# A change to a kernel

A Trainium2 kernel in raw Bass. Each change is traced through the code before it is run; then its result is given, and at the end why.

## The inputs

From the reference program:

~~~python
kernel_name = 'mk_gnn_preln_d2_gnn_r8_2c0e8a'
~~~

The reference program's inputs, by name, type and shape:

~~~text
x: float32 [3750, 256]
src: int32 [63750]
dst: int32 [63750]
edge_type_8: int32 [63750]
L0_gnn_conv_weights: float32 [8, 4, 256, 64]
L0_gnn_attn_l: float32 [8, 4, 64]
L0_gnn_attn_r: float32 [8, 4, 64]
L0_gnn_h_bias: float32 [256]
L1_gnn_W_in: float32 [256, 256]
L1_gnn_b_in: float32 [256]
L1_gnn_W_agg: float32 [3, 256, 256]
L1_gnn_W_self: float32 [3, 256, 256]
L1_gnn_b_hid: float32 [3, 256]
L1_gnn_W_out: float32 [256, 256]
L1_gnn_b_out: float32 [256]
~~~

## The kernel

This version passes the check below. Parts that the changes do not touch are left out, as marked.

~~~python
import concourse.bass as bass
from concourse import mybir
from collections import namedtuple
from contextlib import ExitStack, nullcontext
FP32 = mybir.dt.float32
BF16 = mybir.dt.bfloat16
F16 = mybir.dt.float16
I16 = mybir.dt.int16
I32 = mybir.dt.int32
ALU = mybir.AluOpType
ACT = mybir.ActivationFunctionType
AX = mybir.AxisListType
P = 128
N, E, F, R, H, D = 3750, 63750, 256, 8, 4, 64
# ... lines 15 to 22 left out
U, G = 12, 3
QT = 4
NQT = U // QT
UH = U * H
TB = U * G
# ... lines 28 to 33 left out
NS = T // U
PADSRC = NBLK * P
FE = F + H
RW = FE
# ... lines 38 to 40 left out
WK, CQ = 16, 512
NQ = P // WK
NREAL = -(-N // WK)
# ... lines 44 to 61 left out
class Chain:
    def __init__(self, eng, sem, before=0):
        self.eng, self.sem, self.before, self.n = eng, sem, before, 0
    def link(self, ins):
        ins.then_inc(self.sem, 1)
        self.n += 1
        self.eng.wait_ge(self.sem, self.before + self.n)
def gnn_kernel(nc, x, src, dst, etype, conv_w, attn_l, attn_r, h_bias, w_in, b_in, w_agg, w_self,
               b_hid, w_out, b_out, out):
    ctx = ExitStack()
    with ctx:
# ... lines 73 to 81 left out
        def sem(name):
            names[name] = names.get(name, 0) + 1
            s = nc.alloc_semaphore(f"{name}_{names[name]}")
            phase_sems.append(s)
            return s
# ... lines 87 to 113 left out
        PS = ctx.enter_context(nc.psum_tensor("PS", [P, 8, 512], FP32))
# ... lines 115 to 121 left out
        nodebase, nodeid, dsel = sb("nodebase", [P, NS]), sb("nodeid", [P, NS]), sb("dsel", [P, NS])
# ... lines 123 to 125 left out
        iota_w = sb("iota_w", [P, P])
# ... lines 127 to 169 left out
        built = Build(*[nc.alloc_semaphore(a) for a in ("pair_free", "pair_ready", "window_evicted")])
# ... lines 171 to 175 left out
        def shift_codes(dve, b):
            first, many = FIRST_W[b], BLOCK_W[b]
            dve.wait_ge(s_cl[b % 4], loaded(b))
            dve.wait_ge(built.pair, first * DEPTH + 1)
# ... lines 180 to 183 left out
        def window_dve(dve, w, k):
            dve.wait_ge(built.free, w * DEPTH + DEPTH)
            for j in range(DEPTH):
                s = (w * DEPTH + j) % RING
                dve.tensor_scalar(code[:, s, :], iota_c[:, 0:P], rel[:, k, j:j + 1], None, ALU.is_equal)
                dve.tensor_scalar(other[:, s, :], iota_c[:, :], pairs_in[:, w, j, 1:2], None, ALU.is_equal
                                  ).then_inc(built.pair, 1)
        def window_pe(pe, w):
            wait_past(pe, built.evicted, w + 1 - len(BBS))
            for j in range(DEPTH):
                s = (w * DEPTH + j) % RING
                pe.wait_ge(built.pair, w * DEPTH + (j + 2))
                pe.matmul(PS[:, BBS[w % len(BBS)], :], code[:, s, :], other[:, s, :], start=(j == 0), stop=(j == DEPTH - 1)
                          ).then_inc(built.free, 1)
        def window_act(act, w):
            act.wait_ge(built.free, w * DEPTH + (DEPTH + RING))
            wait_past(act, s_stored[w % KEPT_W], w // KEPT_W * 16)
            act.activation(counts[:, w % KEPT_W, :], PS[:, BBS[w % len(BBS)], :], ACT.Copy).then_inc(built.evicted, 1)
        def window_sp(sp, w):
            sp.wait_ge(built.evicted, w + 1)
# ... lines 204 to 219 left out
        s_io, s_c = sem("iotas"), sem("consts")
# ... lines 221 to 230 left out
        s_pad, s_rl, s_cv = sem("pads_set"), sem("rows_loaded"), sem("rows_converted")
        s_tail = sem("tails_set")
# ... lines 233 to 293 left out
        def tile_ends(flag=None):
            s_fc, s_tp, s_br = sem("ends_picked"), sem("ends_turned"), sem("ends_rowed")
# ... lines 296 to 317 left out
        s_k, s_ks = sem("check_steps"), sem("check_sum")
# ... lines 319 to 356 left out
        def sort_edges(flag, key_array, other_array):
# ... lines 358 to 367 left out
            s_z, s_l, s_e, s_a, s_pk, s_pp, s_pi, s_cp, s_is, s_sd, s_rl, s_rd = [sem(a) for a in (
# ... lines 369 to 372 left out
            with nc.Block() as block:
                @block.sync
                def _(sp):
                    with when(sp, flag):
# ... lines 377 to 384 left out
                        rows = rec_tab.rearrange("(t j) a -> t (j a)", j=P)
# ... lines 386 to 412 left out
                def _(dve):
                    with when(dve, flag):
# ... lines 415 to 458 left out
                        def pick(i, first=False):
                            for s in range(4):
                                if not first:
                                    dve.wait_ge(s_sc[s], i * 16)
                                dve.tensor_copy(idx4[:, s:s + 1], pos_i[:, bass.ds(i * 4 + s, 1)]).then_inc(s_cp, 1)
# ... lines 464 to 483 left out
        def tile_tables(c0, c1, flag=None):
            nc_ = c1 - c0
            cut_at = (c1 - c0) * P
            s_f, s_tt, s_te, s_mk, s_ms, s_bb, s_pa = (
                sem("rows_made"), sem("rows_turned"), sem("tiles_made"), sem("masks_made"), sem("masks_stored"),
                sem("base_spread"), sem("pairs_packed"))
# ... lines 490 to 493 left out
            with nc.Block() as block:
                @block.vector
                def _(dve):
                    with when(dve, flag):
# ... lines 498 to 516 left out
                        for i, to in enumerate((typ_t, dstloc, fidx_i, code_t, col_t)):
# ... lines 518 to 523 left out
                            while at < c1 * P:
# ... lines 525 to 534 left out
                                e.link(dve.tensor_tensor(
                                    to[:, at:end].rearrange("p (s u) -> p s u", s=many),
                                    got[:, at - c0 * P:end - c0 * P].rearrange("p (s u) -> p s u", s=many),
                                    nodebase[:, sub:sub + many].unsqueeze(2).to_broadcast(
# ... lines 539 to 552 left out
                def _(pool):
                    with when(pool, flag):
# ... lines 555 to 557 left out
                        c.link(pool.tensor_scalar(k, cut(key), BIG, None, ALU.mult))
                        c.link(pool.memset(m[:, :, 0, 0:1], 0.0))
                        c.link(pool.tensor_tensor(m[:, :, 0, 1:P], k[:, :, 0:P - 1], k[:, :, 1:P], ALU.subtract))
                        c.link(pool.tensor_tensor(m[:, :, 1, :], k[:, :, 0:1].to_broadcast([P, nc_, P]), k, ALU.subtract))
                        c.link(pool.tensor_tensor(m[:, :, 2, :], k, k[:, :, P - 1:P].to_broadcast([P, nc_, P]),
# ... lines 563 to 586 left out
        s_w, s_wc, s_ws, s_ri, s_rw, s_xz = (sem("window_steps"), sem("windows_counted"), sem("window_sums"),
                                             sem("row_masks"), sem("row_masks_stored"), sem("x_zeroed"))
# ... lines 589 to 601 left out
        with nc.Block() as block:
            @block.vector
            def _(dve):
                dve.memset(x_all[:, NBLK - 1:32, :], 0.0).then_inc(s_xz, 1)
                c = Chain(dve, s_w)
                starts = win_f[:, 0:NTW].unsqueeze(1).to_broadcast([P, CT, NTW])
                first = small[:, 51:51 + CT]
                c.link(dve.tensor_scalar(ends, key[:, :, GRAIN - 1:P:GRAIN], float(NQ), None, ALU.mult))
                for g in range(PARTS_T):
                    c.link(dve.tensor_tensor(ended[:, g, :, :], ends[:, :, g:g + 1].to_broadcast([P, CT, NTW]), starts,
                                             ALU.is_lt))
                c.link(dve.tensor_scalar(first, key[:, :, 0], float(NQ), -float(P), ALU.mult, ALU.add))
                c.link(dve.tensor_tensor(begun, first.unsqueeze(2).to_broadcast([P, CT, NTW]), starts, ALU.is_lt))
# ... lines 615 to 618 left out
                while at < T - DUP:
                    size = min(512, T - DUP - at)
                    c.link(dve.tensor_tensor(same_t[:, 0:size], base_r[0:1, at + DUP:at + DUP + size],
                                             base_r[0:1, at:at + size], ALU.is_equal))
# ... lines 623 to 629 left out
                c.link(dve.scalar_tensor_tensor(small[0:1, 29:30], small[0:1, 30:31], small[0:1, 26:27],
                                                small[0:1, 29:30], ALU.mult, ALU.add))
# ... lines 632 to 636 left out
                c.link(dve.tensor_scalar(edge0, PS[0:1, 7, 0:NTW], float(GRAIN), None, ALU.mult))
                c.link(dve.tensor_scalar(small[0:1, 35:36], small[0:1, 27:28], float(P), None, ALU.mult))
# ... lines 639 to 655 left out
                c.link(dve.tensor_scalar(small[0:1, 36:36 + NC - 1], iota_w[0:1, 1:NC], float(CW), None, ALU.mult))
                c.link(dve.tensor_tensor(
                    below, row.unsqueeze(1).to_broadcast([1, NC - 1, spots]),
                    small[0:1, 36:36 + NC - 1].unsqueeze(2).to_broadcast([1, NC - 1, spots]), ALU.is_lt))
# ... lines 660 to 681 left out
            def _(pool):
# ... lines 683 to 688 left out
                c.link(pool.tensor_scalar(csx[:, :, 1:U + 1], csx[:, :, 1:U + 1], BIG, None, ALU.mult))
                c.link(pool.memset(csx[:, :, 0:1], -BIG))
                c.link(pool.tensor_tensor(cbx[:, :, 0:U - 1], base3[:, :, 0:U - 1], base3[:, :, 1:U], ALU.subtract))
                c.link(pool.tensor_scalar(cbx[:, :, 0:U - 1], cbx[:, :, 0:U - 1], BIG, None, ALU.mult))
# ... lines 693 to 696 left out
                c.link(pool.tensor_scalar(cnx, cnx, BIG, None, ALU.mult))
            @block.sync
            def _(sp):
# ... lines 700 to 704 left out
                for buf, v in ((hb_b, h_bias), (bout_b, b_out)):
                    sp.dma_start(buf[:, :], v.rearrange("(o n) -> o n", o=1).to_broadcast([P, F])).then_inc(s_ld, 16)
# ... lines 707 to 712 left out
                for a, n in ((csx, U + 1), (cbx, U), (cnx, U)):
                    for h in range(H):
                        sp.dma_start(rm_tab[:, at:at + n].unsqueeze(0), a).then_inc(s_rw, 16)
                        at += n
                sp.wait_ge(s_rw, 16 * 3 * H)
# ... lines 718 to 720 left out
        def ln_stats(dve, rows, c, slot, stats_done, var_ready):
            for b in range(4):
                dve.bn_stats(stats[:, slot, b, :], rows(b)).then_inc(stats_done, 1)
# ... lines 724 to 727 left out
        def ln_finish(dve, rows, c, slot, std_done, rstd_done, hn_ready, to):
# ... lines 729 to 731 left out
            for b in range(4):
                dve.tensor_scalar(to[:, b, :], rows(b), mv[:, slot, b, 0:1], rstd[:, slot, b:b + 1],
                                  ALU.subtract, ALU.mult).then_inc(hn_ready, 1)
        s_bs, s_vr, s_sd, s_rs, s_hn, s_tp, s_ht, s_el, s_ee, s_et = [sem(x) for x in (
            "stats_done", "var_ready", "std_done", "rstd_done", "hn_ready", "hn_turned", "ht_ready",
            "el_ready", "el_kept", "el_stored")]
        s_pr, s_pp = sem("products"), sem("pool_products")
        with nc.Block() as block:
            @block.vector
            def _(dve):
                def x_rows(c):
                    return lambda b: x_all[:, bass.ds(c * 4 + b, 1), :].rearrange("p o f -> p (o f)")
                def keep(c, slot):
                    dve.wait_ge(s_el, c + 1)
                    dve.tensor_scalar(elr[:, bass.ds(c * 4, 4), :, :],
                                      PS[:, 4 + slot, 0:256].rearrange("p (b i n) -> p b i n", b=4, i=2),
                                      0.0, None, ALU.add).then_inc(s_ee, 1)
                def step(c, slot, first, last):
# ... lines 750 to 753 left out
                    ln_finish(dve, x_rows(c), c, slot, s_sd, s_rs, s_hn, hN[:, slot, :, :])
# ... lines 755 to 758 left out
                for i in range(2):
                    c.link(dve.tensor_tensor(prod[0], wc[:, 0, :], attn[i], ALU.mult))
                    for k in range(K2):
                        if k == 1:
                            dve.wait_ge(s_pp, i + 1)
                        c.link(dve.tensor_reduce(wlr[:, k, i * RH:(i + 1) * RH],
                                                 prod[k].rearrange("p (c d) -> p c d", d=D), AX.X, ALU.add))
# ... lines 766 to 771 left out
            def _(pool):
                pool.wait_ge(s_at, 16 * (K2 * R + 2))
                for i in range(2):
                    if i == 1:
                        pool.wait_ge(s_pr, 3)
                    pool.tensor_tensor(prod[1], wc[:, 1, :], attn[i], ALU.mult).then_inc(s_pp, 1)
            @block.scalar
            def _(act):
# ... lines 780 to 782 left out
                def step(c, slot, first, last):
# ... lines 784 to 791 left out
                    act.activation(hT[:, :, bass.ds(c * CW, CW)], banks, ACT.Relu).then_inc(s_ht, 1)
# ... lines 793 to 819 left out
            def _(sp):
                sp.wait_ge(s_ld, 16 * 4)
                def store(c, slot, first, last):
                    blocks = min(4, NBLK + 1 - 4 * c) if isinstance(c, int) else 4
                    sp.wait_ge(s_ee, c + 1)
                    sp.dma_start(er_tab[bass.ds(c * CW, blocks * P), :].rearrange("(b p) n -> p b n", p=P),
                                 elr[:, bass.ds(c * 4, blocks), 1, :]).then_inc(s_et, 16)
# ... lines 827 to 835 left out
        ring = work[:, 0:TB * RW].rearrange("p (s f) -> p s f", s=TB)
        onehot = stg[:, 0:U * P].rearrange("p (s n) -> p s n", s=U)
        onehotT = stg[:, U * P:2 * U * P]
        dst_b = stg[:, 3072:3072 + U * P // 2].bitcast(I16)
# ... lines 840 to 842 left out
        fout = stg[:, 7936:7936 + 2 * 2 * FE].rearrange("p (s r f) -> p s r f", s=2, r=2)
# ... lines 844 to 856 left out
        tsel = sb("tsel", [P, U, R, H])
        sc = sb("sc", [P, UH])
        mk = sb("mk", [UH, MW])
        fw, bw, top, shifted = [sb(a, [UH, P]) for a in ("fw", "bw", "top", "shifted")]
        cd = sb("cd", [UH, 2])
        rm = sb("rm", [1, RM])
        cs_row, cb_row, cn_row = (rm[:, 0:H * (U + 1)], rm[:, H * (U + 1):H * (2 * U + 1)], rm[:, H * (2 * U + 1):RM])
        a_row, p_row = [sb(a, [1, H * (U + 1)]) for a in ("a_row", "p_row")]
        q_row, c_row, d_row = [sb(a, [1, UH]) for a in ("q_row", "c_row", "d_row")]
        fac_x, fac = sb("fac_x", [1, 2 * H]), sb("fac", [1, 2 * H])
# ... lines 867 to 872 stand in the diff
        EXT = FE
        (s_fm, s_fe, s_hz, s_in, s_pr) = [nc.alloc_semaphore(a) for a in (
# ... lines 875 to 886 stand in the diff
             "rows_summed", "rows_ready", "rows_stored")]
        def settle(eng, i):
            if not isinstance(i, int):
                eng.sem_inc(passed, 1)
        def num(i, j, per, plus):
            return i * (G * per) + (j * per + plus)
        def after(i, j, d):
            return i + (j + d) // G, (j + d) % G
# ... lines 895 to 899 left out
        s_xl = [sem(f"x_loaded{i}") for i in range(2)]
# ... lines 901 to 926 left out
        with nc.Block() as block:
            @block.gpsimd
            def _(pool):
# ... lines 930 to 932 left out
                def gather(s, sem_, idx):
                    pool.indirect_dma_start(
                        out=ring[:, s, 0:FE], out_offset=None, in_=feat_tab[:, :],
                        in_offset=bass.IndirectOffsetOnAxis(ap=idx, axis=0)).then_inc(sem_, 16)
                with when(pool, 3):
                    for s in range(SUBS):
                        i, j = at(s)
                        for q in range(NQT):
                            if s >= G:
                                pool.wait_ge(s_gat, num(i, j, NQT, q + 1 - (G - 1) * NQT))
                            for u in range(q * QT, (q + 1) * QT):
                                gather(j * U + u, s_ga[j * NQT + q], fidx_i[:, s * U + u:s * U + u + 1])
                with when(pool, 2):
                    n = turns_of(pool)
                    def gathers(i, j):
                        for q in range(NQT):
                            pool.wait_ge(s_ix, num(i, j, NQT, q + 1))
                            settle(pool, i)
                            for u in range(j * U + q * QT, j * U + (q + 1) * QT):
# ... lines 952 to 957 left out
            def _(act):
                act.wait_ge(s_in, 7)
                w = 0
                for b in range(NBLK):
                    for cc in range(4):
# ... lines 963 to 969 left out
                        act.activation(fout[:, slot, :, 0:F], PS[:, cc, :].rearrange("p (r f) -> p r f", r=2), ACT.Copy
                                       ).then_inc(s_fe, 1)
                        act.copy(fout[:, slot, :, F:FE],
                                 elr[:, b, 0, 2 * cc * H:(2 * cc + 2) * H].rearrange("p (r h) -> p r h", r=2)
                                 ).then_inc(s_fe, 1)
                        act.wait_ge(s_fe, 2 * q + 2)
                        act.dma_start(feat_tab[0:PADSRC * R, :].rearrange("(n r) f -> n r f", r=R)[
                            b * P:(b + 1) * P, 2 * cc:2 * cc + 2, :], fout[:, slot, :, :]).then_inc(s_fs[slot], 16)
# ... lines 978 to 983 stand in the diff
                    for u in range(half * QT // 2, (half + 1) * QT // 2):
                        s = j * U + q * QT + u
                        for h in range(H):
                            a = ring[:, s, h * D:(h + 1) * D]
                            ins = act.activation(a, a, ACT.Copy, scale=ring[:, s, F + h:F + h + 1])
                    if half:
                        ins.then_inc(s_sa, 1)
                def index(i, j, q):
                    act.wait_ge(s_gat, num(i, j, NQT, q + 1 + NQT))
                    act.sem_inc(passed, 1)
                    t = (j * NQT + q) * QT
                    act.copy(idx_ring[:, t:t + QT], fidx_i[:, bass.ds(num(i, j, U, G * U + q * QT), QT)]).then_inc(s_ix, 1)
                def keep(i, j):
                    act.wait_ge(s_grp, num(i, j, 1, 2))
                    act.wait_ge(s_hs, num(i, j, 16, 16))
                    act.activation(outs[:, j, 0:EXT], PS[:, OUTS[j], 0:EXT], ACT.Copy).then_inc(s_ev, 1)
                def step(i, j, last=False):
                    nxt = after(i, j, 1)
                    for half in range(2):
                        scale(i, j, 2, half)
# ... lines 1004 to 1006 left out
                    if not last:
                        act.wait_ge(s_rs, num(i, j, 2, 2))
                        weigh(*nxt)
                    keep(i, j)
                    if not last:
                        act.wait_ge(s_ex, num(*nxt, 1, 2))
                        for half in range(2):
                            scale(*nxt, 1, half)
# ... lines 1015 to 1039 left out
                def begin(dynamic):
                    if dynamic:
                        for q in range(G * NQT):
                            act.copy(idx_ring[:, q * QT:(q + 1) * QT], fidx_i[:, q * QT:(q + 1) * QT]).then_inc(s_ix, 1)
                    weigh(0, 0)
                    act.wait_ge(s_ex, 2)
                    for half in range(2):
                        scale(0, 0, 1, half)
                walk(act, step, part, begin)
            @block.tensor
            def _(pe):
# ... lines 1051 to 1064 left out
                def er_of(i, j):
                    pe.wait_ge(s_oT, num(i, j, 1, 1))
# ... lines 1067 to 1069 left out
                    for u in range(U):
                        mm = pe.matmul(PS[:, ERB, u * RH:(u + 1) * RH], onehotT[:, u * P:(u + 1) * P], er_win[:, :],
                                       start=True, stop=True)
                    mm.then_inc(s_er, 1)
                def turn_scores(i, j):
                    pe.wait_ge(s_c1, num(i, j, 1, 1))
                    pe.wait_ge(s_ex, num(i, j, 1, 1))
# ... lines 1077 to 1088 left out
                def turn_back(i, j):
                    pe.wait_ge(s_c4, num(i, j, 1, 1))
                    settle(pe, i)
                    pe.transpose(BACK_PS, shifted[:, :], ident[0:UH, 0:UH]).then_inc(s_bk, 1)
                def old_row(i, j):
                    pe.wait_ge(s_ev, num(i, j, 1, 3))
                    if isinstance(i, int):
                        chosen = dsel[:, i * G + j:i * G + j + 1]
                    else:
                        pe.wait_ge(s_dc, num(i, j, 1, 1))
# ... lines 1099 to 1102 left out
                def quarter_sum(i, j, q):
# ... lines 1104 to 1108 left out
                    if q == 0:
                        pe.wait_ge(s_ev, num(i, j, 1, 1))
                        settle(pe, i)
                    for u in range(QT):
                        t = q * QT + u
                        mm = pe.matmul(PS[:, OUTS[j], 0:EXT], onehot[:, t, :], ring[:, j * U + t, 0:EXT],
                                       start=(t == 0), stop=(t == U - 1), skip_group_check=True)
                    mm.then_inc(s_gat, 1)
                def step(i, j, last=False):
                    nxt, far = after(i, j, 1), ahead(i, j)
                    if not last:
                        turn_scores(*nxt)
                    quarter_sum(i, j, 0)
                    if not last:
                        turn_ends(*nxt)
                    quarter_sum(i, j, 1)
                    if not last:
                        turn_carries(*nxt)
                    old_row(i, j)
                    quarter_sum(i, j, 2)
                    pe.wait_ge(s_rs, num(i, j, 2, 2))
                    settle(pe, i)
                    pe.matmul(PS[0:1, OUTS[j], 0:EXT], ones[0:1, 0:1], carried[:, 0:EXT], start=False, stop=True,
                              skip_group_check=True).then_inc(s_grp, 1)
                    if not last:
                        turn_back(*nxt)
                    if inside(*far):
                        er_of(*far)
                def part(c):
# ... lines 1138 to 1154 left out
                    for b in range(4):
                        for k in range(K2):
                            mm = pe.matmul(BOUND[:, b // 2, (b % 2) * F:(b % 2 + 1) * F],
# ... lines 1158 to 1170 left out
                pe.wait_ge(built.evicted, NREAL)
                walk(pe, step, part, begin)
            @block.vector
            def _(dve):
                dve.memset(outs[:, :, :], 0.0).then_inc(s_in, 1)
                dve.memset(pad_row[:, 0:F], 0.0).then_inc(s_in, 1)
                dve.memset(pad_row[:, F:FE], -BIG).then_inc(s_in, 1)
# ... lines 1178 to 1181 left out
                dve.sem_inc(built.free, RING)
                dve.sem_inc(built.pair, 1)
                dve.sem_inc(s_gat, NQT)
                for s in (s_er, s_sel, s_ex, s_grp):
                    dve.sem_inc(s, 1)
                dve.sem_inc(s_ev, G)
                dve.sem_inc(s_in, 1)
                w = 0
                for b in range(NBLK):
                    many = BLOCK_W[b]
                    shift_codes(dve, b)
# ... lines 1193 to 1204 stand in the diff
                        tmask[:, :, :], typ_t[:, tiles_of(i, j, 0, U)].unsqueeze(2).to_broadcast([P, U, R]),
                        iota_w[:, 0:R].unsqueeze(1).to_broadcast([P, U, R]), ALU.is_equal))
                    dve.wait_ge(s_er, num(i, j, 1, 2))
                    c.link(dve.tensor_tensor(tsel[:, :, :, :].rearrange("p u r h -> p (u r) h"),
                                             PS[:, ERB, 0:U * RH].rearrange("p (n h) -> p n h", h=H),
                                             tmask[:, :, :].rearrange("p u r -> p (u r)").unsqueeze(2)
                                             .to_broadcast([P, U * R, H]), ALU.mult))
                    dve.tensor_reduce(by_head(er_sel[:, j, :]).rearrange("p h t -> p t h"),
                                      tsel[:, :, :, :].rearrange("p u r h -> p u h r"), AX.X, ALU.add).then_inc(s_sel, 1)
                CHAIN = 12
                def score(i, j):
                    for q in range(NQT):
                        dve.wait_ge(s_ga[j * NQT + q], i * (16 * QT) + 16 * QT)
                    dve.wait_ge(s_sel, num(i, j, 1, 2))
                    er = by_head(er_sel[:, j, :]).rearrange("p h t -> p t h")
                    c = Chain(dve, s_kc, num(i, j, CHAIN, 0))
                    c.link(dve.tensor_tensor(by_head(sc[:, :]).rearrange("p h t -> p t h"),
                                             ring[:, j * U:(j + 1) * U, F:FE], er, ALU.add))
                    dve.scalar_tensor_tensor(sc[:, :], sc[:, :], SLOPE, sc[:, :], ALU.mult, ALU.max).then_inc(s_c1, 1)
                def scan(i, j):
# ... lines 1225 to 1230 left out
                    c = Chain(dve, s_kc, num(i, j, CHAIN, 1))
                    c.link(dve.tensor_tensor(top[:, :], fw[:, :], bw[:, :], ALU.max))
                def carry(i, j, first=False):
                    heads = lambda a: a[:, :].rearrange("p (h t) -> p h t", h=H)
                    dve.wait_ge(s_r, num(i, j, 1, 1))
                    if not first:
                        dve.wait_ge(s_fx, num(i, j, 1, 0))
                    c = Chain(dve, s_kc, num(i, j, CHAIN, 2))
                    c.link(dve.tensor_copy(heads(a_row)[:, :, 1:U + 1], by_head(A_PS)))
                    c.link(dve.tensor_tensor_scan(p_row[:, :], cs_row, a_row[:, :], -BIG, ALU.add, ALU.max))
                    c.link(dve.tensor_tensor_scan(q_row[:, ::-1], cb_row[:, ::-1], F_PS[:, ::-1], -BIG, ALU.add, ALU.max))
                    c.link(dve.tensor_tensor(heads(c_row), heads(p_row)[:, :, 0:U], by_head(cn_row), ALU.add))
                    dve.tensor_tensor(heads(d_row)[:, :, 0:U - 1], heads(q_row)[:, :, 1:U], by_head(cn_row)[:, :, 1:U],
                                      ALU.add).then_inc(s_c3, 1)
                    c.link(dve.tensor_tensor(fac_x[:, H:2 * H], heads(q_row)[:, :, 0], heads(c_row)[:, :, 0], ALU.max))
                    c.link(dve.tensor_tensor(fac_x[:, 0:H], heads(c_row)[:, :, 0], fac_x[:, H:2 * H], ALU.subtract))
                    c.link(dve.tensor_copy(heads(a_row)[:, :, 0], heads(p_row)[:, :, U]))
                def bring(i, j):
                    dve.wait_ge(s_fx, num(i, j, 1, 1))
                    dve.wait_ge(s_grp, num(i, j, 1, 1))
                    dve.tensor_tensor(carried[:, 0:F].rearrange("p (h d) -> p h d", h=H),
                                      ROW_PS[:, 0:F].rearrange("p (h d) -> p h d", h=H),
                                      fac[:, 0:H].unsqueeze(2).to_broadcast([1, H, D]), ALU.mult).then_inc(s_rs, 1)
                    dve.tensor_tensor(carried[:, F:EXT], ROW_PS[:, F:EXT], fac[:, 0:H], ALU.mult).then_inc(s_rs, 1)
                def shift(i, j, now=None):
                    dve.wait_ge(s_cd, num(i, j, 1, 1))
                    if now:
                        bring(*now)
                    c = Chain(dve, s_kc, num(i, j, CHAIN, 9))
                    c.link(dve.tensor_copy(cd[:, :], CD_PS))
                    c.link(dve.scalar_tensor_tensor(top[:, :], mk[:, P:2 * P], cd[:, 0:1], top[:, :], ALU.add, ALU.max))
                    c.link(dve.scalar_tensor_tensor(top[:, :], mk[:, 2 * P:MW], cd[:, 1:2], top[:, :], ALU.add, ALU.max))
                    dve.tensor_tensor(shifted[:, :], V_PS, top[:, :], ALU.subtract).then_inc(s_c4, 1)
# ... lines 1264 to 1277 stand in the diff
                    if not isinstance(i, int):
                        dve.tensor_copy(dcol[:, j:j + 1], dsel[:, bass.ds(num(i, j, 1, 0), 1)]).then_inc(s_dc, 1)
                    if not last:
                        score(*nxt)
                    onehots(i, j, NQT - 1)
                    if not last:
                        scan(*nxt)
                    if isinstance(i, int) and inside(*then):
                        select(*then)
                    if inside(*far):
                        make_turned(*far)
                    if not last:
# ... lines 1290 to 1301 stand in the diff
                    if c == NC:
                        return
                    xc = xb[c % 2]
                    dve.wait_ge(s_xl[c % 2], 32 * (c // 2) + 32)
                    dve.wait_ge(s_hl, 16 * c + 16)
                    k = Chain(dve, s_x1, X1_STEPS * c)
                    k.link(dve.tensor_scalar(rden[:, :, :], hin[:, :, F:EXT], 0.5, None, ALU.max))
                    k.link(dve.reciprocal(rden[:, :, :], rden[:, :, :]))
                    heads = hin[:, :, 0:F].rearrange("p b (h d) -> p b h d", h=H)
                    k.link(dve.tensor_tensor(heads, heads, rden[:, :, 0:H].unsqueeze(3).to_broadcast([P, 4, H, D]), ALU.mult))
                    k.link(dve.tensor_tensor(b4(xc), b4(xc), hb_b[:, :].unsqueeze(1).to_broadcast([P, 4, F]), ALU.add))
                    k.link(dve.tensor_tensor(b4(xc), b4(xc), hin[:, :, 0:F], ALU.add))
                    rows = lambda b: b4(xc)[:, b, :]
                    ln_stats(dve, rows, c, 0, s_bs, s_vr)
                    wait_past(dve, s_t2, c)
                    ln_finish(dve, rows, c, 0, s_sd2, s_rs2, s_hn, hn)
                    dve.wait_ge(s_hn, 4 * c + 4)
                    dve.tensor_tensor(b4(xc), b4(xc), bout_b[:, :].unsqueeze(1).to_broadcast([P, 4, F]), ALU.add
                                      ).then_inc(s_xb, 1)
                def begin(dynamic):
                    for v in range(2):
                        make_turned(0, v)
                        select(0, v)
                    if not dynamic:
                        make_turned(0, 2)
                    score(0, 0)
                    scan(0, 0)
# ... lines 1329 to 1336 stand in the diff
                sp.wait_ge(s_in, 7)
                sp.dma_start(feat_tab[PADSRC * R:PADSRC * R + 1, :], pad_row[:, :]).then_inc(s_pr, 16)
                def load_x(c):
                    xc = b4(xb[c % 2])
                    if c == NC - 1:
                        sp.dma_start(xc[:, 0, :], x[c * CW:c * CW + P, :]).then_inc(s_xl[c % 2], 16)
                        sp.dma_start(xc[0:LAST, 1, :], x[c * CW + P:N, :]).then_inc(s_xl[c % 2], 16)
                    else:
                        sp.dma_start(xc, x[c * CW:(c + 1) * CW, :].rearrange("(b p) f -> p b f", p=P)
                                     ).then_inc(s_xl[c % 2], 32)
                w = 0
                for b in range(NBLK):
# ... lines 1349 to 1353 left out
                    if b < NC * 3 and b % 3 == 1:
                        at_row = b // 3 * CW
                        sp.dma_start(h_tab[at_row:at_row + CW, :].rearrange("(b p) f -> p b f", p=P),
                                     outs[:, 0:1, :].to_broadcast([P, 4, RW])).then_inc(s_hz, 16)
                    if b in (24, 26):
                        load_x((b - 24) // 2)
                    if b == 28:
                        sp.dma_start(a_tab[NREAL * P:NTW * P, :].rearrange("(w p) c -> p w c", p=P),
                                     outs[:, 0:1, 0:CQ // 2].bitcast(F16).to_broadcast([P, NTW - NREAL, CQ])
                                     ).then_inc(s_hz, 16)
                sp.wait_ge(s_hz, 16 * (NC + 1))
                sp.sem_inc(s_hs, 16 * G)
# ... lines 1366 to 1368 left out
                def base_of(i, j):
                    sp.load([base_held], base_i[0:1, bass.ds(num(i, j, 1, 0), 1)])
                    return sp.snap(base_held, min_val=0, max_val=N - 1)
                def load_dst(i, j):
                    wait_past(sp, s_oT, num(i, j, 1, 0))
                    settle(sp, i)
                    sp.dma_start(dst_b, dst_tab.rearrange("(o c) p j -> o (c p j)", o=1)[
                        :, bass.ds(num(i, j, U * P, 0), U * P)].to_broadcast([P, U * P])).then_inc(s_db, 16)
                def load_er(i, j):
                    sp.wait_ge(s_er, num(i, j, 1, 1))
                    settle(sp, i)
                    sp.dma_start(er_win[:, :], er_tab[bass.ds(base_of(i, j), P), :]).then_inc(s_ew, 16)
                def load_masks(i, j):
                    wait_past(sp, s_c4, num(i, j, 1, 0))
                    settle(sp, i)
                    rows = mask_tab.rearrange("c p n -> (c p) n")
                    for h in range(H):
                        sp.dma_start(mk[h * U:(h + 1) * U, :], rows[bass.ds(num(i, j, U, 0), U), :]).then_inc(s_mk, 16)
                    sp.dma_start(rm[:, :], rm_tab[bass.ds(num(i, j, 1, 0), 1), :]).then_inc(s_mk, 16)
                def store_group(i, j):
                    sp.wait_ge(s_ev, num(i, j, 1, 4))
                    settle(sp, i)
                    sp.wait_ge(s_hs, num(i, j, 16, 16 * G))
                    settle(sp, i)
                    sp.dma_start(h_tab[bass.ds(base_of(i, j), P), :], outs[:, j, :]).then_inc(s_hs, 16)
                def load_h(c, stores):
                    sp.wait_ge(s_hs, stores)
# ... lines 1396 to 1449 left out
                with when(sp, 2):
# ... lines 1451 to 1465 left out
                    for s, per in ((s_mk, 16 * (H + 1)), (s_db, 16), (s_ew, 16)):
                        sp.wait_ge(s, n * (G * per) + 2 * per)
                        sp.sem_inc(passed, 1)
                for k in range(KEPT_W):
                    sp.wait_ge(s_stored[k], 16 * ((NREAL + KEPT_W - 1 - k) // KEPT_W))
        end_phase()
        again = Build(*[sem(a) for a in ("pair_free", "pair_ready", "window_evicted")])
        s_rt, s_as, s_rs = sem("rest_taken"), sem("counts_stored"), sem("rest_stored")
        REAL = NTW
        past_held = {}
        def pairs_of(eng, w):
            if eng.engine not in past_held:
                past_held[eng.engine] = [eng.alloc_register(f"pairs{j}") for j in range(2)]
            eng.load(past_held[eng.engine], past_i[0:1, bass.ds(w, 2)])
            return [eng.snap(eng.snap(r) & 2047, min_val=0, max_val=T + NTW) for r in past_held[eng.engine]]
        def ring_slot(buf, p):
            return buf[:, bass.ds(p & (RING - 1), 1), :].rearrange("p o n -> p (o n)")
        with nc.Block() as block:
            @block.vector
            def _(dve):
                with when(dve, 1):
                    dve.sem_inc(s_rt, 1)
                    dve.sem_inc(again.free, RING)
                    dve.sem_inc(again.evicted, 1)
                    with dve.Fori(0, REAL) as w:
                        first, upto = pairs_of(dve, w)
                        lo = dve.value_load(lo_i[0:1, bass.ds(w, 1)], min_val=0, max_val=T - 1)
                        with dve.Fori(first, upto) as p:
                            t = (p - first + lo).with_bounds(min_val=0, max_val=T - 1)
                            dve.wait_ge(again.free, p + 1)
                            dve.tensor_scalar(ring_slot(code, p), iota_c[:, 0:P], win_f[:, bass.ds(w, 1)],
                                              code_t[:, bass.ds(t, 1)], ALU.add, ALU.is_equal)
                            dve.tensor_scalar(ring_slot(other, p), iota_c[:, :], col_t[:, bass.ds(t, 1)], None,
                                              ALU.is_equal).then_inc(again.pair, 1)
                        dve.wait_ge(again.evicted, w + 2)
                        dve.wait_ge(s_rs, w * 16 + 16)
# ... lines 1502 to 1504 left out
            def _(pe):
                with when(pe, 1):
                    with pe.Fori(0, REAL) as w:
# ... lines 1508 to 1516 left out
                        pe.wait_ge(again.evicted, w + 2)
# ... lines 1518 to 1520 left out
            def _(act):
                with when(act, 1):
                    with act.Fori(0, REAL) as w:
# ... lines 1524 to 1526 left out
                        act.activation(counts[:, 0, :], PS[:, BBS[0], :], ACT.Copy).then_inc(again.evicted, 1)
            @block.sync
            def _(sp):
                with when(sp, 1):
                    sp.sem_inc(s_as, 16)
                    sp.sem_inc(s_rs, 16)
                    with sp.Fori(0, REAL) as w:
                        sp.wait_ge(again.evicted, w + 2)
                        sp.dma_start(a_tab[bass.ds(w * P, P), :], counts[:, 0, :]).then_inc(s_as, 16)
                        sp.wait_ge(s_rt, w + 2)
                        sp.dma_start(res_tab[bass.ds(w * P, P), :], counts[:, 1, :]).then_inc(s_rs, 16)
                    sp.wait_ge(s_as, REAL * 16 + 16)
                    sp.wait_ge(s_rs, REAL * 16 + 16)
# ... lines 1540 to 1546 left out
        y_sb = [kept(f"y_sb{i}", [P, NBLK, 3, F], BF16) for i in range(2)]
# ... lines 1548 to 1552 left out
        rows_in = kept("rows_in", [P, 2, KB, F])
        mean = kept("mean", [P, K2, CQ])
        left = kept("left", [P, 4, F])
# ... lines 1556 to 1561 left out
        (s_dp, s_da, s_dg, s_rg, s_rv, s_yh, s_yr, s_ym, s_y0, s_use, s_mean, s_self, s_sum, s_h, s_rows, s_hi, s_tf,
         s_mid, s_lo, s_rf, s_rl) = [sem(a) for a in (
# ... lines 1564 to 1566 left out
        s_yl = [sem(f"y0_loaded{i}") for i in range(2)]
        s_al = [sem(f"a_loaded{i}") for i in range(SLOTS)]
        s_xl = [sem(f"x1_loaded{i}") for i in range(2)]
        s_ot = [sem(f"out_stored{i}") for i in range(2)]
        with nc.Block() as block:
            @block.sync
            def _(sp):
# ... lines 1574 to 1593 left out
                for ug in range(NU):
# ... lines 1595 to 1606 left out
                    with sp.If(flag > 0):
                        with sp.Fori(0, NBLK) as kb:
# ... lines 1609 to 1612 left out
                            sp.dma_start(r_sb[:, 0:n], by_q(res_tab)[u, bass.ds(kb * P, P), 0:n]).then_inc(s_rl, 16)
# ... lines 1614 to 1646 left out
            def _(pe):
# ... lines 1648 to 1658 left out
                def rows(ug):
# ... lines 1660 to 1662 left out
                    for b in range(blocks_of[u]):
                        for k in range(K2):
                            mm = pe.matmul(PS[:, 6 + b // 2, (b % 2) * F:(b % 2 + 1) * F],
# ... lines 1666 to 1720 left out
            def _(dve):
# ... lines 1722 to 1752 left out
                for ug in range(NU):
# ... lines 1754 to 1764 left out
                    dve.tensor_tensor(mean[:, :, 0:n], SUMS(ug, n),
                                      rdeg[:, u, 0:n].unsqueeze(1).to_broadcast([P, K2, n]), ALU.mult).then_inc(s_mean, 1)
# ... lines 1767 to 1802 left out
~~~

## The check

Each version is built for the chip and then run in the instruction-level simulator with its race detector on. The run must end, and the outputs must be finite and agree with the reference within bounds. A version can fail by a data race, a semaphore race, a deadlock, NaN or inf, wrong values, a read of memory that it has not written, or a refusal by the build. The simulator fills memory that was never written with NaN and refuses most reads of bytes that still belong to an earlier tile. The race detector takes semaphore waits and drains, with what follows from them, as order. Queue order serves between TensorE's matmuls and transposes, except in the row-tile case below; on another engine it does not order a compute instruction's write after an earlier compute instruction's read, whatever the distance. It also counts as data races, when nothing orders them, two engines on one PSUM bank and 32-partition quadrant, reads included; two matmuls from different row tiles of one tiling mode into one bank and quadrant; and two Pool instructions in which different Q7 cores both read or both write the same 16 partitions, the cores being counted from each operand's start partition. A wait on an engine's compute instruction covers its earlier compute instructions. Most reads of SBUF or PSUM bytes last written under another tensor's name are refused, padding included.

## Change 1, to the kernel above

~~~diff
--- before.py
+++ after.py
@@ -867,6 +867,8 @@
         carried = sb("carried", [1, RW])
         pad_row = sb("pad_row", [1, FE])
         rden = sb("rden", [P, 4, H])
+        IOTA_PS, ONE_PS = PS[:, 4, 0:P], PS[:, 4, P:P + 1]
+        WEIGHT_PS = PS[:, 4, 2 * P:2 * P + QT * H].rearrange("p (t h) -> p t h", h=H)
         V_PS, A_PS, F_PS = PS[0:UH, CHB, 0:P], PS[0:1, CHB, 128:128 + UH], PS[0:1, CHB, 176:176 + UH]
         CD_PS, BACK_PS, ROW_PS = PS[0:UH, CHB, 224:226], PS[:, CHB, 0:UH], PS[0:1, CHB, 226:226 + FE]
         by_head = lambda a: a.rearrange("p (h t) -> p h t", h=H)
@@ -875,12 +877,13 @@
             "feat_summed", "feat_kept", "h_zeroed", "step_buffers_set", "pad_row_stored")]
         s_fs = [nc.alloc_semaphore(f"feat_stored{i}") for i in range(2)]
         (s_ix, s_gat, s_sa, s_sd, s_oh, s_db, s_ew, s_oT, s_er, s_sel, s_mk, s_c1, s_v, s_c2, s_r, s_c3, s_cd, s_c4,
-         s_bk, s_ex, s_fx, s_rs, s_grp, s_ev, s_hs, s_kc, s_kp, s_dc) = [sem(a) for a in (
+         s_bk, s_ex, s_fx, s_rs, s_grp, s_ev, s_hs, s_kc, s_kp, s_dc, s_ip) = [sem(a) for a in (
              "idx_ready", "quarter_summed", "quarters_scaled", "first_quarter_scaled", "onehots_ready", "dst_loaded",
              "er_window_loaded", "onehotT_ready", "er_ready", "er_selected", "masks_loaded", "scores_ready",
              "scores_turned", "rows_scanned", "ends_rowed", "carries_ready", "carries_turned", "shifted_ready",
              "shifted_turned", "weights_ready", "carry_factor_ready", "carried_ready", "group_summed", "group_kept",
-             "group_stored", "chain_links", "select_links", "row_chosen")]
+             "group_stored", "chain_links", "select_links", "row_chosen",
+             "psum_constants_set")]
         (s_w, s_hl, s_sx, s_x1, s_xb, s_bs, s_vr, s_sd2, s_rs2, s_hn, s_t2, s_ht, s_wi, s_h0, s_t3, s_tb, s_st) = [sem(a) for a in (
              "weights_loaded", "h_loaded", "x1_stored", "x1_steps", "x1_biased", "stats_done", "var_ready",
              "std_done", "rstd_done", "hn_ready", "hn_turned", "ht_ready", "input_layer_summed", "h0_kept",
@@ -978,6 +981,7 @@
                 def weigh(i, j):
                     tiles = ring[:, j * U:(j + 1) * U, F:FE]
                     act.wait_ge(s_bk, num(i, j, 1, 1))
+                    act.activation(WEIGHT_PS, by_head(BACK_PS)[:, :, 0:QT].rearrange("p h t -> p t h"), ACT.Exp)
                     act.activation(tiles, by_head(BACK_PS).rearrange("p h t -> p t h"), ACT.Exp).then_inc(s_ex, 1)
                     act.activation(fac[:, 0:H], fac_x[:, 0:H], ACT.Exp).then_inc(s_fx, 1)
                 def scale(i, j, q, half):
@@ -1193,12 +1197,16 @@
                     for k in range(many):
                         window_dve(dve, w + k, k)
                     w += many
+                dve.wait_ge(built.evicted, NREAL)
+                dve.tensor_copy(IOTA_PS, iota_w[:, :]).then_inc(s_ip, 1)
+                dve.memset(ONE_PS, 1.0).then_inc(s_ip, 1)
+                dve.wait_ge(s_ip, 2)
                 tiles_of = lambda i, j, q, n: bass.ds(num(i, j, U, q * QT), n)
                 def make_turned(i, j):
                     dve.wait_ge(s_db, num(i, j, 16, 16))
                     dve.wait_ge(s_er, num(i, j, 1, 1))
-                    dve.tensor_scalar(onehotT, dst_b, nodeid[:, bass.ds(num(i, j, 1, 0), 1)], None, ALU.is_equal
-                                      ).then_inc(s_oT, 1)
+                    dve.scalar_tensor_tensor(onehotT, dst_b, nodeid[:, bass.ds(num(i, j, 1, 0), 1)],
+                                             ONE_PS.to_broadcast([P, U * P]), ALU.is_equal, ALU.mult).then_inc(s_oT, 1)
                 def select(i, j):
                     c = Chain(dve, s_kp, num(i, j, 2, 0))
                     c.link(dve.tensor_tensor(
@@ -1264,14 +1272,14 @@
                 def onehots(i, j, q):
                     dve.wait_ge(s_gat, num(i, j, NQT, q + 1))
                     dve.tensor_tensor(
-                        onehot[:, q * QT:(q + 1) * QT, :], iota_w[:, :].unsqueeze(1).to_broadcast([P, QT, P]),
+                        onehot[:, q * QT:(q + 1) * QT, :], IOTA_PS.unsqueeze(1).to_broadcast([P, QT, P]),
                         dstloc[:, tiles_of(i, j, q, QT)].unsqueeze(2).to_broadcast([P, QT, P]), ALU.is_equal
                     ).then_inc(s_oh, 1)
                 def scale(i, j):
                     dve.wait_ge(s_ex, num(i, j, 1, 2))
                     tiles = slice(j * U, j * U + QT)
                     rows = ring[:, tiles, 0:F].rearrange("p u (h d) -> p u h d", h=H)
-                    dve.tensor_tensor(rows, rows, ring[:, tiles, F:FE].unsqueeze(3).to_broadcast([P, QT, H, D]), ALU.mult
+                    dve.tensor_tensor(rows, rows, WEIGHT_PS.unsqueeze(3).to_broadcast([P, QT, H, D]), ALU.mult
                                       ).then_inc(s_sd, 1)
                 def step(i, j, last=False):
                     nxt, then, far = after(i, j, 1), after(i, j, 2), ahead(i, j)
@@ -1290,12 +1298,12 @@
                         carry(*nxt)
                         onehots(*nxt, 0)
                         shift(*nxt, now=(i, j))
-                        onehots(*nxt, 1)
                     else:
                         dve.wait_ge(s_cd, num(*nxt, 1, 1))
                         bring(i, j)
                     if not last:
                         scale(*nxt)
+                        onehots(*nxt, 1)
                     if not isinstance(i, int):
                         select(*then)
                 def part(c):
@@ -1329,8 +1337,8 @@
                     carry(0, 0, first=True)
                     shift(0, 0)
                     onehots(0, 0, 0)
+                    scale(0, 0)
                     onehots(0, 0, 1)
-                    scale(0, 0)
                 walk(dve, step, part, begin)
             @block.sync
             def _(sp):
~~~

### Trace

1. The hunks, in order.
   - Views: `IOTA_PS` = PSUM bank 4 columns 0..127, `ONE_PS` = column 128, `WEIGHT_PS` = columns 256..287 seen as [P, 4, 8] (QT=4, H=8). All 128 partitions, fp32.
   - Semaphore list: one more name, `s_ip`, with one more string.
   - ACT `weigh`: an extra Exp from `BACK_PS` (bank CHB) into `WEIGHT_PS` (bank 4), before the old Exp into `ring`.
   - DVE after the window loop: wait on `built.evicted`, fill `IOTA_PS` and `ONE_PS`, wait `s_ip` 2.
   - DVE `make_turned`: `tensor_scalar` becomes `scalar_tensor_tensor` with `ONE_PS` as second tensor.
   - DVE `onehots`: first input moves from SBUF `iota_w` to `IOTA_PS`. DVE `scale`: weights come from `WEIGHT_PS`, not `ring`.
   - DVE `step`: `onehots(*nxt, 1)` moves from before to after `scale(*nxt)`.
   - DVE `begin`: `onehots(0, 0, 1)` moves after `scale(0, 0)`.

2. Are the operands legal? `weigh` reads `by_head(BACK_PS)[:, :, 0:QT]`: 8 heads by 4 tiles, turned to [P, 4, 8], equal to `WEIGHT_PS`. ScalarE may read PSUM and write fp32 to it. `make_turned`: in0 `dst_b` in SBUF, the pointer scalar `nodeid` in SBUF, in1 `ONE_PS` in PSUM, broadcast to U*P = 1536. `onehots` and `scale` each have one PSUM and one SBUF tensor. The Trainium skill's PSUM page allows a VectorE instruction one PSUM tensor input at most, and each has exactly one. All start at partition 0. Columns 0..287 lie inside one 512-column bank. No refusal follows.

3. Are the constants written before they are read? `dve.tensor_copy(IOTA_PS, iota_w[:, :])` and `dve.memset(ONE_PS, 1.0)` each add 1 to `s_ip`, and `dve.wait_ge(s_ip, 2)` needs both. `make_turned` and `onehots` run later, from `begin`. `WEIGHT_PS` is written by `weigh` before the Exp that carries `s_ex`. `scale` waits `s_ex >= num(i, j, 1, 2)`, so 2 for (0, 0) against a preset of 1. A wait on the second Exp covers the first. The values are sound too: eq times 1.0 is unchanged, and the weights are the same Exp in fp32.

4. Does the window phase still use bank 4 when the constants land? Windows use `BBS[w % len(BBS)]`, whose value is left out. `window_act` is the evictor and adds 1 to `built.evicted` per window, so `dve.wait_ge(built.evicted, NREAL)` follows the last ACT read, and that read waited for the PE matmuls through `built.free`. Can this wait hang? All pairs up to NREAL have been issued by DVE at that point. PE waits `built.pair >= w*DEPTH + j + 2`, met with the preset of 1 plus the j+1 pairs of window w; ACT follows PE. Nothing printed in that phase waits for later DVE work. It closes. The feature sums on `PS[:, cc, :]`, cc 0..3, are other banks. The values of `OUTS`, `ERB`, `CHB` and `BOUND` are left out, so whether any of them is bank 4 is not judged.

5. Bank 4 now has two engines: ACT writes `WEIGHT_PS`, DVE reads all three views. Disjoint columns do not help. The PSUM page of the Trainium skill states that two engines on one bank and quadrant collide whatever the address. So every DVE access to bank 4 needs an order against every `weigh`.
   In the loop, for nxt: ACT `weigh(*nxt)` waits `s_bk`, which PE `turn_back` raises after `pe.wait_ge(s_c4, num(i, j, 1, 1))`, which the last instruction of DVE `shift(*nxt)` raises. The forbidden interval on DVE is therefore from that `s_c4` to the wait on `s_ex` in `scale(*nxt)`.
   DVE order in `step`, `select` aside: `score`, `onehots(i, j, NQT - 1)`, `scan`, `make_turned(*far)`, `carry(*nxt)`, `onehots(*nxt, 0)`, `shift(*nxt, now=(i, j))`, `scale(*nxt)`, `onehots(*nxt, 1)`. Everything reading bank 4 stands before the `s_c4` increment and is covered by it, or after the `s_ex` wait. That explains the move of `onehots(*nxt, 1)`. For a middle trip (i=5, j=1), nxt (5, 2): the `s_c4` target is 18 and the `s_ex` target is 19 with the preset. It closes.

6. Reuse of `WEIGHT_PS`: `scale(*nxt)` reads it on DVE; the next `weigh` waits for a later `s_c4`, issued on DVE after that read, and a wait on it covers the read. On the last trip there is no `weigh` and no `scale`. It closes.

7. The first trip, `begin`: does the same interval hold no reads? The lines are `carry(0, 0, first=True)`, `shift(0, 0)`, `onehots(0, 0, 0)`, `scale(0, 0)`, `onehots(0, 0, 1)`.
   `shift(0, 0)` ends with `.then_inc(s_c4, 1)`, so `s_c4` = 1. PE `turn_back(0, 0)` waits for 1, transposes into `BACK_PS` and adds 1 to `s_bk`. ACT `begin` runs `weigh(0, 0)`: wait `s_bk >= 1`, then Exp into `WEIGHT_PS`, bank 4, 128 partitions.
   DVE meanwhile runs `onehots(0, 0, 0)`: `dve.wait_ge(s_gat, 1)`, already met by the preset `dve.sem_inc(s_gat, NQT)` of 4, then a `tensor_tensor` over QT*P = 512 elements reading `IOTA_PS`, bank 4, 128 partitions. Only `onehots(0, 0, 1)` was moved behind the `s_ex` wait; this one stayed between `shift` and `scale`.

8. Does anything else order that pair? For DVE first: ACT would need a wait on `s_oh` from `onehots(0, 0, 0)` or something after it. `weigh(0, 0)` waits only for `s_bk`; `turn_back` waits only for `s_c4` and, for static i, `settle` does nothing. `s_c4` precedes the read. For ACT first: DVE would need `s_ex` or `s_fx` before `onehots(0, 0, 0)`; its only wait is `s_gat`, and the preset meets it. The `s_ex` wait comes one instruction later, in `scale(0, 0)`. PE's own `begin` is left out, but no printed line makes PE wait for `s_oh` before `turn_back`; the printed use of the one-hots is `quarter_sum`, after the weights. The pair stays unordered on the printed code.

9. Correction of step 5: its finding covers `step` only; in `begin` the order of `onehots(…, 0)` and `shift` is reversed, so its closing argument fails there. Remaining place: the ACT read of `BACK_PS` by the new Exp sits in the same guarded spot as the old one, after `s_bk`, and closes.

10. Weighing: operands, fills, waits and counts close, and no hang or wrong value is seen. The fault is the DVE read of `IOTA_PS` in `onehots(0, 0, 0)` beside the ACT write of `WEIGHT_PS` in `weigh(0, 0)`, same bank 4 and all four quadrants, with no semaphore between them. The detector works on order rather than on timing, so it should report this on the first group. The forecast is a data race, as a PSUM bank conflict.

Verdict before the run: it fails with a data race (chance of passing: 6 in 100).

### Result

The version failed with a data race.

~~~text
PsumBankConflict: PSUM bank conflict (core 0): Activation WRITE(PS) and the earlier DVE READ(PS) both use PSUM bank 4, partitions 0-31, and nothing orders them: the earlier instruction is DVE instruction #1700 and engine Activation is only synchronized with DVE instructions through #1699.
Prior Instruction I-18569 : DVE TensorTensor wait:S[quarter_summed_1]>=1 out=[dt.float32@stg_set:[[9216, 128], [1, 512]]] in=[dt.float32@PS_set+2048:[[4096, 128], [0, 4], [1, 128]], dt.float16@dstloc_set:[[896, 128], [1, 4], [0, 128]]] op=AluOpType.is_equal  update:S[onehots_ready_1]++1
Current Instruction I-5733 : ACT Activation wait:S[shifted_turned_1]>=1 out=[dt.float32@PS_set+2304:[[4096, 128], [1, 16]]] in=[dt.float32@PS_set+1536:[[4096, 128], [1, 4], [12, 4]], 0, 1, 0] func=ActivationFunctionType.Exp 
~~~

## Trying a fix

Steps 7 and 8 found it: DVE #1700 is `onehots(0, 0, 0)` reading `IOTA_PS`, while `s_c4` covers Activation only through #1699, the end of `shift(0, 0)`. The bank 4 write is `WEIGHT_PS`. The repair can put that read before `s_c4`, as `step` does.

~~~diff
--- before.py
+++ after.py
@@ -1336,6 +1336,6 @@
                     scan(0, 0)
                     carry(0, 0, first=True)
+                    onehots(0, 0, 0)
                     shift(0, 0)
-                    onehots(0, 0, 0)
                     scale(0, 0)
                     onehots(0, 0, 1)
~~~

The moved read precedes the `s_c4` increment, which reaches `weigh(0, 0)` through `turn_back` and `s_bk`; `onehots(0, 0, 1)` stays behind the `s_ex` wait. The `s_gat` preset still meets the moved wait, so no hang or count change follows, and `step` already has this order. The remaining risk is another user of bank 4 in left-out lines, such as `ERB`, `OUTS`, `BOUND` or the banks of `part`, hidden by the first report. A pass is likely. Chance of passing: 85 in 100.

The patched version passed the check.

The run confirms the order: `onehots(0, 0, 0)` now precedes the `s_c4` increment, and nothing else is reported; the patched version was not run on a chip. The patch cures the fault and keeps every part of the change. It gives up the overlap of the first group's quarter-0 one-hots with `turn_back(0, 0)` and `weigh(0, 0)`. On the printed lines, placing that read after the `s_ex` wait in `scale(0, 0)`, beside `onehots(0, 0, 1)`, would order the pair as well; that was not run.

## Why change 1 failed

The rule stands in the check and on the PSUM page of the Trainium skill: two engines on one bank and quadrant collide, disjoint columns included. Before the change, `begin` had the same order, but `onehots` read `iota_w` in SBUF and `weigh` wrote no bank 4. A chip that overlaps the two would raise `PSUM_COLLISION` and likely read wrong data; not run.

The trace in hindsight. The forecast was right, and step 7 decided it, with step 8 ruling out any other order; the message names that pair.

False numbers:
- Step 1's "columns 256..287 seen as [P, 4, 8]" and step 2's "8 heads by 4 tiles" take H as 8. The code sets R = 8 and H = 4, so the view is [P, 4, 4], columns 256..271; the message's 16 elements agree.
- Step 2's "Columns 0..287" is therefore 0..271.
- Step 7's "of 4" is wrong: NQT = 12 // 4 = 3, which still meets the wait for 1.

Step 4 left `BBS`, `OUTS`, `ERB`, `CHB` and `BOUND` open. The message's input offset 1536 puts `BACK_PS` in bank 3; the others stay unprinted, but the patched version passed, so no unordered use of bank 4 by another engine remained for the detector to report. Step 8 rested partly on PE's left-out `begin`; the result settles that no order came from there.

To carry over. When a change makes two engines share a PSUM bank and 32-partition quadrant, check the prologue as well as the loop body. Every pair of their accesses, reads included, needs an order that semaphore waits or drains give: for instance, one engine's access is, or comes before, a compute instruction whose increment the other's access waits for, directly or through further semaphores.
